# Reordering of the per-batch prologue across the tensor, scalar and vector engines (gate layer, dt chain, first query, key and gate work)

A Trainium2 kernel in raw Bass, reviewed for correctness before it was run.

## The reference

~~~python
import numpy as np
import jax
import jax.numpy as jnp
def _softmax(x, axis=-1):
    return jax.nn.softmax(x, axis=axis)
def _gelu(x):
    return jax.nn.gelu(x, approximate=True)
def _silu(x):
    return jax.nn.silu(x)
def _sigmoid(x):
    return jax.nn.sigmoid(x)
def _layernorm(x, axis=-1, eps=1e-05):
    m = jnp.mean(x, axis=axis, keepdims=True)
    v = jnp.var(x, axis=axis, keepdims=True)
    return (x - m) / jnp.sqrt(v + eps)
def _scatter_add(tgt, idx, src, axis=0):
    return tgt.at[idx].add(src)
def _segment_sum(src, seg, n):
    return jax.ops.segment_sum(src, seg, n)
kernel_name = 'mk_recurrent_d1_jaxref_r8_0b3c7f'
def setup_inputs(seed: int=0):
    np.random.seed(seed)
    _w = jnp.asarray
    def _L0_attn_setup():
        import jax, jax.numpy as jnp
        import numpy as np
        from jax import lax
        H, KVH, D, CHUNK = (32, 8, 128, 128)
        ROPE_THETA = 10000.0
        RMS_EPS = 1e-05
        def _rope_tables(L):
            inv_freq = 1.0 / ROPE_THETA ** (jnp.arange(0, D, 2, dtype=jnp.float32) / D)
            ang = jnp.arange(L, dtype=jnp.float32)[:, None] * inv_freq
            cos = jnp.concatenate([jnp.cos(ang), jnp.cos(ang)], axis=-1)[:, None, :]
            sin = jnp.concatenate([jnp.sin(ang), jnp.sin(ang)], axis=-1)[:, None, :]
            return (cos, sin)
        def _apply_rope(x, cos, sin):
            half = D // 2
            rot = jnp.concatenate([-x[..., half:], x[..., :half]], axis=-1)
            return x * cos + rot * sin
        key = jax.random.key(seed)
        ks = jax.random.split(key, 10)
        B, L, HID = (1, 512, 512)
        s = lambda fan: 1.0 / np.sqrt(fan)
        return {'hidden_states': jax.random.normal(ks[0], (B, L, HID), jnp.float32), 'Wq': jax.random.normal(ks[1], (H * D, HID), jnp.float32) * s(HID), 'Wk': jax.random.normal(ks[2], (KVH * D, HID), jnp.float32) * s(HID), 'Wv': jax.random.normal(ks[3], (KVH * D, HID), jnp.float32) * s(HID), 'Wo': jax.random.normal(ks[4], (HID, H * D), jnp.float32) * s(H * D), 'Wg': jax.random.normal(ks[5], (H * D, HID), jnp.float32) * (s(HID) * 2 ** (-2.5)), 'Win': jax.random.normal(ks[6], (H, HID), jnp.float32) * s(HID), 'dt_bias': jnp.zeros((H,), jnp.float32), 'A_log_bias': jnp.log(jax.random.uniform(ks[7], (H,), jnp.float32, 1.0, 16.0)), 'gnorm_w': jnp.ones((D,), jnp.float32)}
    _L0_attn_in = _L0_attn_setup()
    def _L0_ffn_setup():
        import jax, jax.numpy as jnp
        import numpy as np
        B, T, D_IN, D_OUT = (8, 256, 512, 512)
        N_LORAS, RANK = (16, 32)
        SCALING = 1.0
        key = jax.random.key(seed)
        ks = jax.random.split(key, 8)
        std = 1.0 / D_IN ** 0.5
        x = jax.random.normal(ks[0], (B, T, D_IN), dtype=jnp.float32)
        idx = jax.random.randint(ks[1], (B,), 0, N_LORAS)
        gate = jax.nn.one_hot(idx, N_LORAS, dtype=jnp.float32)
        kernel = jax.random.normal(ks[2], (D_IN, D_OUT), dtype=jnp.float32) * std
        bias = jnp.zeros((D_OUT,), dtype=jnp.float32)
        lora_A = jax.random.normal(ks[3], (N_LORAS, RANK, D_IN), dtype=jnp.float32) * std
        lora_B = jax.random.normal(ks[4], (N_LORAS, D_OUT, RANK), dtype=jnp.float32) * 0.01
        lora_A_shared = jax.random.normal(ks[5], (RANK, D_IN), dtype=jnp.float32) * std
        lora_B_shared = jax.random.normal(ks[6], (D_OUT, RANK), dtype=jnp.float32) * 0.01
        return {'x': x, 'gate': gate, 'kernel': kernel, 'bias': bias, 'lora_A': lora_A, 'lora_B': lora_B, 'lora_A_shared': lora_A_shared, 'lora_B_shared': lora_B_shared}
    _L0_ffn_in = _L0_ffn_setup()
    _d = {'L0_attn_hidden_states': _L0_attn_in['hidden_states'], 'L0_attn_Wq': _L0_attn_in['Wq'], 'L0_attn_Wk': _L0_attn_in['Wk'], 'L0_attn_Wv': _L0_attn_in['Wv'], 'L0_attn_Wo': _L0_attn_in['Wo'], 'L0_attn_Wg': _L0_attn_in['Wg'], 'L0_attn_Win': _L0_attn_in['Win'], 'L0_attn_dt_bias': _L0_attn_in['dt_bias'], 'L0_attn_A_log_bias': _L0_attn_in['A_log_bias'], 'L0_attn_gnorm_w': _L0_attn_in['gnorm_w'], 'L0_ffn_gate': _L0_ffn_in['gate'], 'L0_ffn_kernel': _L0_ffn_in['kernel'], 'L0_ffn_bias': _L0_ffn_in['bias'], 'L0_ffn_lora_A': _L0_ffn_in['lora_A'], 'L0_ffn_lora_B': _L0_ffn_in['lora_B'], 'L0_ffn_lora_A_shared': _L0_ffn_in['lora_A_shared'], 'L0_ffn_lora_B_shared': _L0_ffn_in['lora_B_shared']}
    _x0 = _d['L0_attn_hidden_states']
    _d['L0_attn_hidden_states'] = jax.random.normal(jax.random.fold_in(jax.random.key(seed), 1), (2, 1024, 512), dtype=_x0.dtype)
    del _x0
    return _d
def reference(L0_attn_hidden_states, L0_attn_Wq, L0_attn_Wk, L0_attn_Wv, L0_attn_Wo, L0_attn_Wg, L0_attn_Win, L0_attn_dt_bias, L0_attn_A_log_bias, L0_attn_gnorm_w, L0_ffn_gate, L0_ffn_kernel, L0_ffn_bias, L0_ffn_lora_A, L0_ffn_lora_B, L0_ffn_lora_A_shared, L0_ffn_lora_B_shared):
    def _L0_attn_ref(hidden_states, Wq, Wk, Wv, Wo, Wg, Win, dt_bias, A_log_bias, gnorm_w):
        import jax, jax.numpy as jnp
        import numpy as np
        from jax import lax
        H, KVH, D, CHUNK = (32, 8, 128, 128)
        ROPE_THETA = 10000.0
        RMS_EPS = 1e-05
        def _rope_tables(L):
            inv_freq = 1.0 / ROPE_THETA ** (jnp.arange(0, D, 2, dtype=jnp.float32) / D)
            ang = jnp.arange(L, dtype=jnp.float32)[:, None] * inv_freq
            cos = jnp.concatenate([jnp.cos(ang), jnp.cos(ang)], axis=-1)[:, None, :]
            sin = jnp.concatenate([jnp.sin(ang), jnp.sin(ang)], axis=-1)[:, None, :]
            return (cos, sin)
        def _apply_rope(x, cos, sin):
            half = D // 2
            rot = jnp.concatenate([-x[..., half:], x[..., :half]], axis=-1)
            return x * cos + rot * sin
        B, L, HID = hidden_states.shape
        NC = L // CHUNK
        q = (hidden_states @ Wq.T).reshape(B, L, H, D)
        k = (hidden_states @ Wk.T).reshape(B, L, KVH, D)
        v = (hidden_states @ Wv.T).reshape(B, L, KVH, D)
        cos, sin = _rope_tables(L)
        q = _apply_rope(q, cos, sin)
        k = _apply_rope(k, cos, sin)
        k = jnp.repeat(k, H // KVH, axis=2)
        v = jnp.repeat(v, H // KVH, axis=2)
        dt = jax.nn.softplus(hidden_states @ Win.T + dt_bias)
        A = -jnp.exp(A_log_bias)
        g = dt * A
        def chunked(t):
            return t.transpose(0, 2, 1, 3).reshape(B, H, NC, CHUNK, D)
        qc, kc = (chunked(q), chunked(k))
        xc = chunked(v * dt[..., None])
        gc = g.transpose(0, 2, 1).reshape(B, H, NC, CHUNK)
        G = jnp.cumsum(gc, axis=-1)
        scores = jnp.einsum('bhnid,bhnjd->bhnij', qc, kc)
        idx = jnp.arange(CHUNK)
        causal = idx[:, None] >= idx[None, :]
        decay = jnp.where(causal, jnp.exp(G[..., :, None] - G[..., None, :]), 0.0)
        y_intra = jnp.einsum('bhnij,bhnjd->bhnid', scores * decay, xc)
        Glast = G[..., -1:]
        k_dec = kc * jnp.exp(Glast - G)[..., None]
        cstates = jnp.einsum('bhnjd,bhnje->bhnde', k_dec, xc)
        chunk_decay = jnp.exp(G[..., -1])
        def step(state, inp):
            dec, cs = inp
            return (state * dec + cs, state)
        init = jnp.zeros((B, H, D, D), hidden_states.dtype)
        _, prev = lax.scan(step, init, (chunk_decay.transpose(2, 0, 1)[..., None, None], cstates.transpose(2, 0, 1, 3, 4)))
        prev = prev.transpose(1, 2, 0, 3, 4)
        y_inter = jnp.einsum('bhnid,bhnde->bhnie', qc * jnp.exp(G)[..., None], prev)
        y = (y_intra + y_inter).reshape(B, H, L, D).transpose(0, 2, 1, 3)
        rms = jnp.sqrt(jnp.mean(jnp.square(y), axis=-1, keepdims=True) + RMS_EPS)
        y = y / rms * gnorm_w
        gate = (hidden_states @ Wg.T).reshape(B, L, H, D)
        y = y * (gate * jax.nn.sigmoid(gate))
        return y.reshape(B, L, H * D) @ Wo.T
    def _L0_ffn_ref(x, gate, kernel, bias, lora_A, lora_B, lora_A_shared, lora_B_shared):
        import jax, jax.numpy as jnp
        import numpy as np
        B, T, D_IN, D_OUT = (8, 256, 512, 512)
        N_LORAS, RANK = (16, 32)
        SCALING = 1.0
        base_out = jnp.matmul(x, kernel) + bias
        b = gate.shape[0]
        x_flat = x.reshape(b, -1, x.shape[-1])
        A_eff = jnp.einsum('bn,nri->bri', gate, lora_A)
        B_eff = jnp.einsum('bn,nor->bor', gate, lora_B)
        Ax = jnp.einsum('bri,bti->btr', A_eff, x_flat)
        delta_flat = jnp.einsum('bor,btr->bto', B_eff, Ax)
        Ax_s = jnp.einsum('ri,bti->btr', lora_A_shared, x_flat)
        delta_flat = delta_flat + jnp.einsum('or,btr->bto', lora_B_shared, Ax_s)
        delta = delta_flat.reshape(x.shape[:-1] + (kernel.shape[-1],))
        return base_out + (SCALING * delta).astype(base_out.dtype)
    x = L0_attn_hidden_states
    xn = _layernorm(x, axis=-1)
    s = _L0_attn_ref(xn, L0_attn_Wq, L0_attn_Wk, L0_attn_Wv, L0_attn_Wo, L0_attn_Wg, L0_attn_Win, L0_attn_dt_bias, L0_attn_A_log_bias, L0_attn_gnorm_w)
    g = _silu(_L0_ffn_ref(xn, L0_ffn_gate, L0_ffn_kernel, L0_ffn_bias, L0_ffn_lora_A, L0_ffn_lora_B, L0_ffn_lora_A_shared, L0_ffn_lora_B_shared))
    x = x + s * g
    return x
_drawn_inputs = setup_inputs
def setup_inputs(seed=0):
    import zlib
    import numpy as np
    out = dict(_drawn_inputs(seed))
    spreads = {'L0_attn_dt_bias': (0.0, 0.8), 'L0_attn_gnorm_w': (1.0, 0.6), 'L0_ffn_bias': (0.0, 2.0)}
    factors = {'L0_attn_Win': 3.073,
     'L0_attn_A_log_bias': 3.915,
     'L0_ffn_gate': 8.0,
     'L0_ffn_lora_A': 8.0,
     'L0_ffn_lora_B': 8.0,
     'L0_ffn_lora_A_shared': 29.087,
     'L0_ffn_lora_B_shared': 29.144,
     'L0_ffn_kernel': 8.0}
    for name, (base, spread) in spreads.items():
        noise = np.random.default_rng([zlib.crc32(name.encode()), seed]).standard_normal(out[name].shape)
        drawn = base * np.exp(spread * noise) if base else spread * noise
        out[name] = jnp.asarray(drawn.astype(out[name].dtype))
    for name, factor in factors.items():
        out[name] = (out[name] * factor).astype(out[name].dtype)
    return out
~~~

## The kernel before

This version passed the check below.

Parts that the change does not touch are left out, as marked.

~~~python
from contextlib import ExitStack
import numpy as np
import concourse.bass as bass
from concourse import mybir
from concourse.alu_op_type import AluOpType as ALU
ACT = mybir.ActivationFunctionType
F32 = mybir.dt.float32
F32R = mybir.dt.float32r
P = 128
BATCH, SEQ, HID = 2, 1024, 512
HEADS, GROUPS, D = 32, 8, 128
R = HEADS // GROUPS
KT = HID // P
C = 128
CH = SEQ // C
UNIT = 512
CU = UNIT // C
STEPS = GROUPS * CH
NLORA, RANK = 16, 32
LB = 4
NT = NLORA * RANK // P
KERN = 4
QGKV, WO = 10, 4
SLABS = QGKV + WO
STREAM = KERN + GROUPS * SLABS
RING = 4
SLOT = [m % RING for m in range(SLABS)]
PER_GROUP = [SLOT.count(r) for r in range(RING)]
USES = [1 + len(range(r, QGKV, RING)) + PER_GROUP[r] * (GROUPS - 1) + 1 for r in range(RING)]
BACK = [2, 2, 6, 6] + [RING] * (SLABS - RING)
LN_EPS = 1e-5
RMS_EPS = 1e-5
G_MIN = -43.0
FILL = -1e30
# ... lines 35 to 38 left out
def build(nc, x, wstream, kern, win, lora_a, lora_b, shared_a, shared_b, gate, dt_bias, a_log, gnorm,
          bias, cos_t, sin_t, cos_n, sin_n, consts, out):
    ctx = ExitStack()
    with ctx:
        def sb(name, cols, dt=F32, rows=P):
            return ctx.enter_context(nc.sbuf_tensor(name, [rows, cols], dt))
        def sem(name):
            return ctx.enter_context(nc.semaphore(name))
        gl_dram = nc.dram_tensor("gate_layer", (BATCH * SEQ, HID), F32, kind="Internal").ap()
        cum_dram = nc.dram_tensor("decay_rows", (BATCH * 2 * P, C), F32, kind="Internal").ap()
# ... lines 49 to 52 left out
        wl = sb("wl", SLABS * 512, F32R)
        raw = sb("raw", RING * 512)
        q32 = sb("q32", 2 * R * UNIT)
        s32 = sb("s32", 2 * R * UNIT)
# ... lines 57 to 96 left out
        pS, pY, pZ, pC, pO, pQ, pG, pK = [
            ctx.enter_context(nc.psum_tensor(n, [P, 512], F32))
# ... lines 99 to 112 left out
        NEG, W = range(2)
        DT, CD = range(2)
# ... lines 115 to 135 left out
        SK, SA, SB, SX = QGKV, 8, 4, 2
# ... lines 137 to 140 left out
        tables_in = sem("tables_in")
        raw_in = [sem(f"raw_in{i}") for i in range(RING)]
        gb_in = [sem(f"gb_in{i}") for i in range(2)]
        fin_in = [sem(f"fin_in{i}") for i in range(CH)]
        cum_out = sem("cum_out")
        gl_out = [sem(f"gl_out{i}") for i in range(2)]
        gl_late = sem("gl_late")
        out_out = [sem(f"out_out{i}") for i in range(2)]
# ... lines 149 to 155 left out
        (a_vsh, a_sh, a_wh, a_eg, a_dec, a_qh, a_y2, a_y2h, a_v, a_vh, a_knh, a_ln, a_r, a_kth, a_yh,
         a_e, a_u, a_sg) = act_sems = [sem("act_" + n) for n in act_names]
        dve_names = ("scal", "negg", "s_decayed", "vs_lo", "s_lo", "rope", "w_lo", "acc", "krope", "k32",
                     "v_lo", "kn_lo", "state", "kt_lo", "ysq_lo", "ygated", "gclamp")
        (v_scal, v_neg, v_sf, v_vsl, v_sl, v_rope, v_wl, v_acc, v_kr, v_k, v_vl, v_knl, v_st,
# ... lines 161 to 165 left out
        p0 = {n: sem("p0_" + n) for n in (
            "win_hi", "win_lo", "shared_hi", "ash_lo", "shared_lo", "mix", "logits", "logits_sb", "logits_t", "a_eff", "b_eff", "ab_hi", "ab_lo",
            "z", "abs", "u", "w", "ln_w", "d", "rd", "lr", "lru", "tiny", "soft", "dt", "exp_a", "g",
            "cum", "cum_sb", "neg_cum", "last", "rows_sb", "chunk_decay", "rest", "exp_rest", "w_state")}
        ax_pe, ax_hi, ax_lo, gl_pe, gl_z, gl_c, gl_e, gl_u, gl_s, gl_g = [
            sem("gl_" + n) for n in ("ax", "ax_hi", "ax_lo", "pe", "z", "clamp", "exp", "ln", "sigm", "gated")]
        fin_m, fin_a, fin_early = sem("fin_mul"), sem("fin_add"), sem("fin_add_early")
# ... lines 173 to 188 left out
        GL_OUT = (CH - 2) // 2 * 16
# ... lines 190 to 209 left out
        def credit(eng, sems):
            for s_ in sems:
                eng.sem_inc(s_, 1)
        @block.sync
        def _(sp):
# ... lines 215 to 231 left out
            def steps(b, g, last):
                T = b * STEPS + g * CH
                N = b * STREAM + KERN + g * SLABS + QGKV
# ... lines 235 to 244 left out
            with sp.Fori(0, BATCH) as b:
# ... lines 246 to 248 left out
                for i in range(4):
                    x_tile(i)
                for s_, value in (
                        (v_st, after(b * STEPS - 1)), (pe_cs, after(b * STEPS - 1)),
                        (pe_s, after(b * STEPS - 1)),
                        (fin_early, after(b * CU - 1)),
                        (out_safe[0], after(b - 1))):
                    sp.wait_ge(s_, value)
                    sp.sem_inc(passed, 1)
                for dst, src in (
# ... lines 259 to 271 left out
                def gate_layer_out(tiles):
                    for i in tiles:
                        sp.wait_ge(gl_g, after(b * CH + i))
                        sp.dma_start(gl_dram[bass.ds((b * CH + i) * P, P), :], gl_res[i]
                                     ).then_inc(gl_out[i % 2] if i < CH - 2 else gl_late, 16)
                def first_load(pairs):
                    for m, k in pairs:
                        slab_load(b * STREAM + KERN + m, m % RING, RING, wstream[k * P:(k + 1) * P, :])
                order = prologue_order()
                first_load(order[0:4])
                gate_layer_out(range(CH - 2))
                first_load(order[4:8])
                sp.wait_ge(p0["rows_sb"], b + 1)
                for k in range(2):
# ... lines 286 to 291 left out
                decay_rows(0, b * STEPS, b * (CH * GROUPS))
                first_load(order[8:10])
                steps(b, 0, False)
                with sp.Fori(1, GROUPS - 1) as g:
                    steps(b, g, False)
                steps(b, GROUPS - 1, True)
                for s_ in gl_out:
                    sp.wait_ge(s_, (b + 1) * GL_OUT)
                    sp.sem_inc(passed, 1)
                sp.wait_ge(gl_late, (b + 1) * 32)
                sp.sem_inc(passed, 1)
                for half in range(2):
# ... lines 304 to 308 left out
                    tile_back(b, range(half * CU, (half + 1) * CU))
            for s_ in out_safe:
                sp.wait_ge(s_, after(BATCH - 1))
        @block.tensor
        def _(pe):
            credit(pe, pe_sems + [ln_tr, ax_pe, gl_pe])
            def mm(o, l, r, start, stop):
                return nc.tensor.matmul(o, l, r, start=start, stop=stop)
# ... lines 317 to 342 left out
            def keys_values(c, tile, n):
# ... lines 344 to 351 left out
                last.then_inc(pe_kv, 1)
            def key_transpose(c):
                pe.wait_ge(v_k, after(c)); pe.wait_ge(a_v, after(c))
                nc.tensor.transpose(pK[:, 256:384], k32[:, :], ident).then_inc(pe_kt, 1)
# ... lines 356 to 390 left out
            def steps(b, g, first, last):
                T = b * STEPS + g * CH
                N = b * STREAM + KERN + g * SLABS + QGKV
                for s in range(CH):
# ... lines 395 to 411 left out
                    if not (last and s == CH - 1):
                        key_transpose(t + 1)
                    if first and s == 0:
                        sum_squares(t)
# ... lines 416 to 419 left out
            with pe.Fori(0, BATCH) as b:
                pe.wait_ge(cst_in, 2 * 16)
                pe.wait_ge(ones_done, 1)
                def x_transpose(i):
# ... lines 424 to 430 left out
                    last.then_inc(ln_tr, 1)
                def logits(half):
                    if half == 0:
                        pe.wait_ge(p0["win_lo"], b + 1)
                    pe.wait_ge(ln_xl, after(b * CH + half * CU + CU - 1))
                    for kt in range(KT):
                        cols = slice(kt * HEADS, (kt + 1) * HEADS)
                        tok = slice(half * UNIT, (half + 1) * UNIT)
                        last = mm3([pQ, pG][half][0:HEADS, :], knh[:, cols], knl[:, cols], xh_v[:, kt, tok],
                                   xl_v[:, kt, tok], kt == 0, kt == KT - 1)
                    last.then_inc(p0["logits"], 1)
                def lora_matrices():
                    pe.wait_ge(lora_in, (b + 1) * 32)
# ... lines 444 to 452 left out
                def lora_rows(q):
# ... lines 454 to 465 left out
                    last.then_inc(ax_pe, 1)
                def gate_layer(i):
                    gate_layer_kernel(i)
                    gate_layer_lora(i)
                def gate_layer_kernel(i):
                    n = b * CH + i
                    if i == 0:
                        pe.wait_ge(v_wl, after(b * STREAM + KERN - 1))
                    if i >= 2:
                        pe.wait_ge(gl_z, after(n - 2))
                    tok = slice(i * C, (i + 1) * C)
                    bank = gl_bank[i % 2]
                    for kt in range(KT):
                        w = slice((SK + kt) * 512, (SK + kt + 1) * 512)
                        mm3(bank[:, :], xh_v[:, kt, tok], xl_v[:, kt, tok], wh[:, w], wl[:, w], kt == 0, False)
                def gate_layer_lora(i):
                    bank = gl_bank[i % 2]
                    pe.wait_ge(ax_lo, after(b * LB + i // 2))
                    a = slice(SX * 512 + i * C, SX * 512 + (i + 1) * C)
                    w = slice((SB + i // 2) * 512, (SB + i // 2 + 1) * 512)
                    mm3(bank[:, :], wh[0:64, a], wl[0:64, a], wh[0:64, w], wl[0:64, w], False, True
                        ).then_inc(gl_pe, 1)
                x_transpose(0)
                x_transpose(1)
                x_transpose(2)
                x_transpose(3)
                lora_matrices()
                gate_layer_kernel(0)
                gate_layer_kernel(1)
                x_transpose(4)
                x_transpose(5)
                lora_rows(0)
                gate_layer_lora(0)
                gate_layer_lora(1)
                logits(0)
                x_transpose(6)
                lora_rows(1)
                gate_layer(2)
                gate_layer(3)
                x_transpose(7)
                lora_rows(2)
                gate_layer(4)
                logits(1)
                gate_layer(5)
                pe.wait_ge(p0["logits_sb"], b + 1)
                pe.sem_inc(passed, 1)
                for c in range(CH):
                    last = nc.tensor.transpose(pQ[:, c * HEADS:(c + 1) * HEADS],
                                               dtT[c // CU][:, (c % CU) * C:(c % CU + 1) * C],
                                               ident[0:HEADS, 0:HEADS])
                last.then_inc(p0["logits_t"], 1)
                lora_rows(3)
                gate_layer(6)
                gate_layer(7)
                pe.wait_ge(p0["g"], b + 1)
                mm(pC[:, 0:256], tri, gb[:, 512:768], True, True).then_inc(p0["cum"], 1)
                base, P0 = b * STREAM + KERN, b * STEPS
                pe.wait_ge(gl_z, after(b * CH + CH - 2))
                keys_values(P0, 0, base + nth(9))
                pe.wait_ge(p0["cum_sb"], b + 1)
                mm(pY[:, 0:256], sel, k_cum, True, True)
                for k in range(2):
                    last = nc.tensor.transpose(pS[:, k * P:(k + 1) * P], k_cum[:, k * P:(k + 1) * P], ident)
                last.then_inc(p0["last"], 1)
                for h in range(R):
                    queries(P0 + h, h, 0, base + nth(2 * h))
                    gates(P0 + h, h, 0, base + nth(2 * h + 1))
                    if h == 0:
                        key_transpose(P0)
                steps(b, 0, True, False)
                with pe.Fori(1, GROUPS - 1) as g:
                    steps(b, g, False, False)
                steps(b, GROUPS - 1, False, True)
        @block.scalar
        def _(act):
            credit(act, act_sems + [ln_lnv, ln_rstd, ln_xh, ax_hi, gl_e, gl_u, gl_s])
            act.preload_act_table_set("natural_log_exp_and_others")
            act.wait_ge(cst_in, 2 * 16)
            nc.scalar.activation(ones_r[:, :], ones, ACT.Copy).then_inc(ones_done, 1)
            def f(o, i, func, **kw):
                return nc.scalar.activation(o, i, func, **kw)
            def w_hi_at(n, slot, loaded, k, scale=1.0):
                act.wait_ge(raw_in[slot], loaded)
                f(slab(wh, k), raw[:, slot * 512:(slot + 1) * 512], ACT.Copy, scale=scale).then_inc(a_wh, 1)
            def w_hi_first(b, base, m, k):
                w_hi_at(base + m, m % RING, 16 * (b * USES[m % RING] + 2 + m // RING), k)
            def w_hi(b, g, N, m, k):
                slot = SLOT[m]
                nth = [j for j in range(SLABS) if SLOT[j] == slot].index(m)
                before = 1 + len(range(slot, QGKV, RING))
                w_hi_at(N + m, slot, 16 * (b * USES[slot] + before + g * PER_GROUP[slot] + nth + 1), k,
                        gnc[:, 0:1] if m < WO else 1.0)
            def state_values(t, s):
                act.wait_ge(a_v, after(t))
                act.wait_ge(pe_cs, after(t - 1))
                for h in range(R):
                    last = f(vsh[:, h * D:(h + 1) * D], v32, ACT.Copy, scale=ahead_v[:, W, s, h:h + 1])
                last.then_inc(a_vsh, 1)
            def scores_hi(t):
                act.wait_ge(v_sf, after(t))
                act.wait_ge(pe_ss, after(t - 1))
                f(sh[:, :], dec[:, :], ACT.Copy).then_inc(a_sh, 1)
            def exp_cum(c, par, T):
                act.wait_ge(gb_in[par % 2], 8 * T + 16 * (par // 2 + 1))
                act.wait_ge(g_qe, after(c - 1))
                f(eg[:, :], gb[:, (par % 2) * 512:(par % 2 + 1) * 512], ACT.Exp).then_inc(a_eg, 1)
            def decay(c, cc):
                act.wait_ge(g_mask, after(c))
# ... lines 574 to 611 left out
            def sigmoid(pre, sig, sems, k, ready, free):
                e_, u_, s_ = sems
                act.wait_ge(ready, after(k))
                if free is not None:
# ... lines 616 to 619 left out
                act.wait_ge(u_, after(k))
                f(sig[:, :], sig[:, :], ACT.Exp, scale=-1.0).then_inc(s_, 1)
            def gate_sigmoid(p):
                sigmoid(gcb, sg, (a_e, a_u, a_sg), p, v_gc, (g_silu, p - 1))
            def next_decay(c, par, T, b, g):
# ... lines 625 to 628 left out
            def steps(b, g, first, last):
                T = b * STEPS + g * CH
                N = b * STREAM + KERN + g * SLABS + QGKV
                for s in range(CH):
# ... lines 633 to 636 left out
                    if not (last and s > CU):
                        gate_sigmoid(t + CU - 1)
                    if nxt and last and s > CU:
                        q_hi(t + 1, (s + 1) % CH)
# ... lines 641 to 672 left out
            with act.Fori(0, BATCH) as b:
                act.wait_ge(cst_in, 2 * 16)
                act.wait_ge(p0_const, 1)
                base, P0 = b * STREAM + KERN, b * STEPS
                def tile_rstd(i):
                    n = b * CH + i
# ... lines 679 to 681 left out
                    f(rstd[:, i % 2:i % 2 + 1], rstd[:, i % 2:i % 2 + 1], ACT.Exp, scale=-0.5).then_inc(ln_rstd, 1)
                def tile_sigmoid(i):
                    n = b * CH + i
                    sigmoid(gl_pre[i % 2], gl_sig[i % 2], (gl_e, gl_u, gl_s), n, gl_c,
                            (gl_g, n - 2) if i >= 2 else None)
                def rows_hi(q):
                    act.wait_ge(ax_pe, after(b * LB + q))
                    f(wh[0:64, SX * 512 + q * 256:SX * 512 + (q + 1) * 256], [pC, pZ][q % 2][0:64, 0:256],
                      ACT.Copy).then_inc(ax_hi, 1)
                tile_rstd(0)
                tile_rstd(1)
                x_hi(f, act, b, 0)
                tile_rstd(2)
                x_hi(f, act, b, 1)
                tile_rstd(3)
                x_hi(f, act, b, 2)
                x_hi(f, act, b, 3)
                act.wait_ge(small_in, (b + 1) * 128)
                f(a_shared(wh), ash_all, ACT.Copy)
                f(b_shared(wh), bsh_all, ACT.Copy).then_inc(p0["shared_hi"], 1)
                f(knh[:, :], win32, ACT.Copy).then_inc(p0["win_hi"], 1)
                act.wait_ge(pe_o, after(P0 - 1))
                for k in range(KERN):
                    w_hi_at(b * STREAM + k, k, USES[k] * 16 * b + 16, SK + k)
                tile_rstd(4)
                tile_rstd(5)
                act.wait_ge(p0["a_eff"], b + 1)
                f(a_cat(wh)[:, :, 0:RANK], pQ[:, :].rearrange("p (m r) -> p m r", r=RANK), ACT.Copy)
                act.wait_ge(p0["b_eff"], b + 1)
                for q in range(LB):
                    last = f(wh[0:RANK, (SB + q) * 512:(SB + q + 1) * 512], pG[q * RANK:(q + 1) * RANK, :],
                             ACT.Copy)
                last.then_inc(p0["ab_hi"], 1)
                x_hi(f, act, b, 4)
                x_hi(f, act, b, 5)
                rows_hi(0)
                tile_rstd(6)
                tile_rstd(7)
                tile_sigmoid(0)
                tile_sigmoid(1)
                x_hi(f, act, b, 6)
                rows_hi(1)
                tile_sigmoid(2)
                x_hi(f, act, b, 7)
                rows_hi(2)
                tile_sigmoid(3)
                order = prologue_order()
                for m, k in order[0:2]:
                    w_hi_first(b, base, m, k)
                tile_sigmoid(4)
                act.wait_ge(p0["logits"], 2 * b + 2)
                act.wait_ge(out_safe[1], after(b - 1))
                act.sem_inc(passed, 1)
                for half in range(2):
                    last = f(dtT[half], [pQ, pG][half][0:HEADS, :], ACT.Copy)
                last.then_inc(p0["logits_sb"], 1)
                tile_sigmoid(5)
                rows_hi(3)
                for m, k in order[2:4]:
                    w_hi_first(b, base, m, k)
                act.wait_ge(p0["z"], b + 1)
                f(soft[1], soft[0], ACT.Abs).then_inc(p0["abs"], 1)
                act.wait_ge(p0["abs"], b + 1)
                f(eg[:, 0:256], soft[1], ACT.Exp, scale=-1.0).then_inc(p0["u"], 1)
                f(expA, expA, ACT.Exp).then_inc(p0["exp_a"], 1)
                act.wait_ge(p0["w"], b + 1)
                f(soft[2], eg[:, 256:512], ACT.Ln).then_inc(p0["ln_w"], 1)
                act.wait_ge(p0["cum"], b + 1)
                f(k_cum, pC[:, 0:256], ACT.Copy).then_inc(p0["cum_sb"], 1)
                tile_sigmoid(6)
                tile_sigmoid(7)
                for m, k in order[4:6]:
                    w_hi_first(b, base, m, k)
                act.wait_ge(p0["last"], b + 1)
                f(eg[:, 0:256], pS[:, 0:256], ACT.Copy).then_inc(p0["rows_sb"], 1)
                f(cd_all, pY[:, 0:256], ACT.Exp).then_inc(p0["chunk_decay"], 1)
                act.wait_ge(p0["g"], b + 1)
                values(P0)
                values_hi(P0)
                act.wait_ge(p0["rest"], b + 1)
                f(rest, rest, ACT.Exp).then_inc(p0["exp_rest"], 1)
                keys_hi(P0)
                for m, k in order[6:8]:
                    w_hi_first(b, base, m, k)
                gate_sigmoid(P0)
                keys_t_hi(P0)
                act.wait_ge(cum_out, (b + 1) * 32)
                exp_cum(P0, 0, P0)
                act.wait_ge(v_neg, after(b * GROUPS))
                state_values(P0, 0)
                gate_sigmoid(P0 + 1)
                for m, k in order[8:10]:
                    w_hi_first(b, base, m, k)
                gate_sigmoid(P0 + 2)
                act.wait_ge(g_q, after(P0 + CU - 1))
                q_hi(P0, 0)
                decay(P0, 0)
                steps(b, 0, True, False)
                with act.Fori(1, GROUPS - 1) as g:
                    steps(b, g, False, False)
                steps(b, GROUPS - 1, False, True)
        @block.vector
        def _(dve):
            credit(dve, dve_sems + [ln_stat, ln_mv, ln_xn, ln_xl, ax_lo, gl_z, gl_c, fin_early])
            dve.sem_inc(fin_m, 1 + CH)
            tt = nc.vector.tensor_tensor
            stt = nc.vector.scalar_tensor_tensor
            def minus(o, whole, hi):
                return tt(o, whole, hi.bitcast(F32), ALU.subtract)
            def w_lo(n, slot, k, scale=None):
                dve.wait_ge(a_wh, after(n))
                src = raw[:, slot * 512:(slot + 1) * 512]
                if scale is None:
                    minus(slab(wl, k), src, slab(wh, k)).then_inc(v_wl, 1)
                else:
                    stt(out=slab(wl, k), in0=src, scalar=scale, in1=slab(wh, k).bitcast(F32),
                        op0=ALU.mult, op1=ALU.subtract).then_inc(v_wl, 1)
            def decayed_scores(t, s):
                dve.wait_ge(pe_s, after(t)); dve.wait_ge(a_dec, after(t))
                for h in range(R):
                    c = slice(h * C, (h + 1) * C)
                    last = stt(out=dec[:, c], in0=pS[:, c], scalar=scal_v[:, DT, s, h:h + 1], in1=dec[:, c],
                               op0=ALU.mult, op1=ALU.mult)
                last.then_inc(v_sf, 1)
            def state_values_lo(t, s):
                dve.wait_ge(a_vsh, after(t))
                for h in range(R):
                    c = slice(h * D, (h + 1) * D)
                    last = stt(out=vsl[:, c], in0=v32, scalar=ahead_v[:, W, s, h:h + 1],
                               in1=vsh[:, c].bitcast(F32), op0=ALU.mult, op1=ALU.subtract)
                last.then_inc(v_vsl, 1)
            def scores_lo(t):
                dve.wait_ge(a_sh, after(t)); dve.wait_ge(v_sf, after(t))
                minus(sl[:, :], dec[:, :], sh[:, :]).then_inc(v_sl, 1)
            def rope(p, usb):
                dve.wait_ge(pe_q, after(p))
                dve.wait_ge(g_q, after(p - 1))
# ... lines 819 to 858 left out
            def gated(t):
                dve.wait_ge(g_t, after(t))
                tt(yw[:, :], pY[:, :], yw[:, :], ALU.mult).then_inc(v_yg, 1)
            def gate_clamp(p):
                dve.wait_ge(pe_g, after(p))
                dve.wait_ge(g_silu, after(p - 1))
# ... lines 865 to 876 left out
            def steps(b, g, first, last):
                T = b * STEPS + g * CH
                N = b * STREAM + KERN + g * SLABS + QGKV
                for s in range(CH):
# ... lines 881 to 898 left out
                    if s == 1:
                        for k, m in o_late:
                            w_lo(N + m, SLOT[m], k, gnc[:, 0:1])
                    if not (last and s >= CU):
                        rope(t + CU, 1 if s < CU else 0)
                    if nxt:
                        key_rope(t + 1, (s + 1) % CH)
# ... lines 906 to 909 left out
                    for k, m in new:
                        w_lo(N + m, SLOT[m], k, gnc[:, 0:1] if m < WO else None)
                    if not (first and s == 0):
                        accumulate(t - 1, (s - 1) % CH, first)
# ... lines 914 to 918 left out
                    if not (last and s >= CU):
                        gate_clamp(t + CU)
            nc.vector.memset(eps_ln, LN_EPS)
            nc.vector.memset(eps_rms, RMS_EPS).then_inc(p0_const, 1)
            with dve.Fori(0, BATCH) as b:
# ... lines 924 to 938 left out
                def normalise(i):
# ... lines 940 to 944 left out
                    nc.vector.tensor_scalar(xn[i % 2], xt[i], mv[:, i % 2, 0:1], rstd[:, i % 2:i % 2 + 1],
                                            ALU.subtract, ALU.mult).then_inc(ln_xn, 1)
                def rows_lo(q):
                    dve.wait_ge(ax_hi, after(b * LB + q))
                    c = slice(SX * 512 + q * 256, SX * 512 + (q + 1) * 256)
                    minus(wl[0:64, c], [pC, pZ][q % 2][0:64, 0:256], wh[0:64, c]).then_inc(ax_lo, 1)
                def pre_silu(i):
                    n = b * CH + i
                    dve.wait_ge(gl_pe, after(n))
                    if i >= 2:
                        dve.wait_ge(gl_g, after(n - 2))
# ... lines 956 to 958 left out
                                            ).then_inc(gl_c, 1)
                statistics(0)
                statistics(1)
                normalise(0)
                normalise(1)
                statistics(2)
                x_lo(0)
                normalise(2)
                statistics(3)
                x_lo(1)
                normalise(3)
                x_lo(2)
                dve.wait_ge(small_in, (b + 1) * 128)
                for t in range(NT):
                    last = tt(mix[:, t, :].rearrange("p (b r) -> p b r", r=RANK),
                              gateP[:, t, :].unsqueeze(2).to_broadcast([P, LB, RANK]),
                              delta.unsqueeze(1).to_broadcast([P, LB, RANK]), ALU.mult)
                last.then_inc(p0["mix"], 1)
                dve.wait_ge(p0["win_hi"], b + 1)
                minus(knl[:, :], win32, knh[:, :]).then_inc(p0["win_lo"], 1)
                x_lo(3)
                for k in range(KERN):
                    w_lo(b * STREAM + k, k, SK + k)
                statistics(4)
                normalise(4)
                statistics(5)
                normalise(5)
                dve.wait_ge(p0["ab_hi"], b + 1)
                minus(a_cat(wl)[:, :, 0:RANK], pQ[:, :].rearrange("p (m r) -> p m r", r=RANK),
                      a_cat(wh)[:, :, 0:RANK])
                for q in range(LB):
                    c = slice((SB + q) * 512, (SB + q + 1) * 512)
                    last = minus(wl[0:RANK, c], pG[q * RANK:(q + 1) * RANK, :], wh[0:RANK, c])
                last.then_inc(p0["ab_lo"], 1)
                x_lo(4)
                x_lo(5)
                rows_lo(0)
                statistics(6)
                normalise(6)
                statistics(7)
                normalise(7)
                pre_silu(0)
                pre_silu(1)
                x_lo(6)
                rows_lo(1)
                pre_silu(2)
                x_lo(7)
                rows_lo(2)
                pre_silu(3)
                dve.wait_ge(ln_xn, after(b * CH + CH - 1))
                nc.vector.memset(acc[:, (CH - 1) * 512:CH * 512], 0.0)
                base, P0 = b * STREAM + KERN, b * STEPS
                order = prologue_order()
                for m_, k in order[0:2]:
                    w_lo(base + m_, m_ % RING, k)
                pre_silu(4)
                pre_silu(5)
                dve.wait_ge(p0["logits_t"], b + 1)
                z, u, w1, lnw, d, m = (soft[0], eg[:, 0:256], eg[:, 256:512], soft[2],
                                       gb[:, 0:256], gb[:, 256:512])
                tt(z.rearrange("p (c h) -> p c h", c=CH), pQ[:, 0:256].rearrange("p (c h) -> p c h", c=CH),
                   dtbB.unsqueeze(1).to_broadcast([P, CH, HEADS]), ALU.add).then_inc(p0["z"], 1)
                rows_lo(3)
                for m_, k in order[2:4]:
                    w_lo(base + m_, m_ % RING, k)
                dve.wait_ge(p0["u"], b + 1)
                nc.vector.tensor_scalar(w1, u, 1.0, None, ALU.add).then_inc(p0["w"], 1)
                dve.wait_ge(p0["w"], b + 1)
                nc.vector.tensor_scalar(d, w1, -1.0, 2.0 ** -25, ALU.add, ALU.max).then_inc(p0["d"], 1)
                stt(out=m, in0=w1, scalar=1.0, in1=u, op0=ALU.is_equal, op1=ALU.mult).then_inc(p0["tiny"], 1)
                dve.wait_ge(p0["d"], b + 1)
                nc.vector.reciprocal(d, d).then_inc(p0["rd"], 1)
                dve.wait_ge(p0["rd"], b + 1); dve.wait_ge(p0["ln_w"], b + 1)
                tt(d, d, lnw, ALU.mult).then_inc(p0["lr"], 1)
                dve.wait_ge(p0["lr"], b + 1)
                tt(d, d, u, ALU.mult).then_inc(p0["lru"], 1)
                dve.wait_ge(p0["lru"], b + 1); dve.wait_ge(p0["tiny"], b + 1)
                tt(d, d, m, ALU.add).then_inc(p0["soft"], 1)
                dve.wait_ge(p0["soft"], b + 1)
                dt = dt_all
                stt(out=dt, in0=z, scalar=0.0, in1=d, op0=ALU.max, op1=ALU.add).then_inc(p0["dt"], 1)
                dve.wait_ge(p0["dt"], b + 1); dve.wait_ge(p0["exp_a"], b + 1)
                stt(out=gb[:, 512:768].rearrange("p (c h) -> p c h", c=CH),
                    in0=dt.rearrange("p (c h) -> p c h", c=CH), scalar=-1.0,
                    in1=expA.unsqueeze(1).to_broadcast([P, CH, HEADS]), op0=ALU.mult, op1=ALU.mult
                    ).then_inc(p0["g"], 1)
                pre_silu(6)
                pre_silu(7)
                dve.wait_ge(p0["cum_sb"], b + 1)
                nc.vector.tensor_scalar(neg_all, k_cum, -1.0, None, ALU.mult
                                        ).then_inc(p0["neg_cum"], 1)
                for m_, k in order[4:6]:
                    w_lo(base + m_, m_ % RING, k)
                dve.wait_ge(p0["last"], b + 1); dve.wait_ge(p0["chunk_decay"], b + 1)
                tt(rest, pY[:, 0:256], k_cum, ALU.subtract).then_inc(p0["rest"], 1)
                dve.wait_ge(tables_in, 4 * 16)
                key_rope(P0, 0)
                values_lo(P0)
                dve.wait_ge(p0["exp_rest"], b + 1)
                tt(w_all, rest, dt, ALU.mult).then_inc(p0["w_state"], 1)
                dve.wait_ge(p0["neg_cum"], b + 1); dve.wait_ge(p0["w_state"], b + 1)
                dve.wait_ge(p0["chunk_decay"], b + 1)
                dve.wait_ge(a_dec, after(P0 - 1)); dve.wait_ge(v_vsl, after(P0 - 1))
                scalars(ahead, 0, b, 0, v_neg)
                keys_lo(P0)
                for s_ in gl_out:
                    dve.wait_ge(s_, (b + 1) * GL_OUT)
                rope(P0, 0)
                dve.wait_ge(gl_g, after(b * CH + CH - 2))
                gate_clamp(P0)
                for m_, k in order[6:8]:
                    w_lo(base + m_, m_ % RING, k)
                keys_t_lo(P0)
                rope(P0 + 1, 0)
                gate_clamp(P0 + 1)
                for m_, k in order[8:10]:
                    w_lo(base + m_, m_ % RING, k)
                rope(P0 + 2, 0)
                gate_clamp(P0 + 2)
                rope(P0 + 3, 0)
                gate_clamp(P0 + 3)
                steps(b, 0, True, False)
                with dve.Fori(1, GROUPS - 1) as g:
                    steps(b, g, False, False)
                steps(b, GROUPS - 1, False, True)
                for i in range(CU, CH):
                    if i == CH - 1:
                        accumulate(b * STEPS + STEPS - 1, i, False)
                    product(b, i)
        @block.gpsimd
        def _(pool):
            credit(pool, pool_sems + [gl_g, fin_a] + out_safe)
            tt = nc.gpsimd.tensor_tensor
            def mask(c, par, T):
                pool.wait_ge(gb_in[par % 2], 8 * T + 16 * (par // 2 + 1))
                pool.wait_ge(a_sh, after(c - 1)); pool.wait_ge(v_sl, after(c - 1))
                pool.sem_inc(passed, 1)
                nc.gpsimd.affine_select(
                    out=dec[:, :], in_=gb[:, (par % 2) * 512:(par % 2 + 1) * 512], compare_op=ALU.is_ge,
                    fill=FILL, base=0, pattern=[[0, R], [1, C]], channel_multiplier=-1).then_inc(g_mask, 1)
            def q_sum(p, par, h):
                pool.wait_ge(v_rope, after(p))
                tt(q_v[:, par, h, :], tq[:, :], tr[:, :], ALU.add).then_inc(g_q, 1)
            def q_lo(c, s):
                pool.wait_ge(a_qh, after(c))
                pool.wait_ge(pe_s, after(c - 1))
                tt(heads(ql[:, :]), chunk_of(q_v, s), heads(qh[:, :]).bitcast(F32), ALU.subtract
                   ).then_inc(g_ql, 1)
            def q_decayed(c, s):
                pool.wait_ge(a_eg, after(c)); pool.wait_ge(g_ql, after(c))
                q = chunk_of(q_v, s)
                tt(q, q, heads(eg[:, :]), ALU.mult).then_inc(g_qe, 1)
            def gated_rms(t, s):
                pool.wait_ge(a_r, after(t))
                tt(heads(yw[:, :]), heads(yw[:, :]), chunk_of(s_v, s), ALU.mult).then_inc(g_t, 1)
            def y_lo(t):
                pool.wait_ge(a_yh, after(t))
# ... lines 1116 to 1126 left out
            def steps(b, g, last):
                T = b * STEPS + g * CH
# ... lines 1129 to 1157 left out
            with pool.Fori(0, BATCH) as b:
# ... lines 1159 to 1163 left out
                for i in range(CH):
# ... lines 1165 to 1167 left out
                    if 2 <= i < CH - 2:
                        pool.wait_ge(gl_out[i % 2], b * GL_OUT + i // 2 * 16)
                    tt(gl_res[i], gl_pre[i % 2][:, :], gl_sig[i % 2][:, :], ALU.mult).then_inc(gl_g, 1)
                P0 = b * STEPS
                pool.wait_ge(gl_g, after(b * CH + CH - 1))
                mask(P0, 0, P0)
                for s_ in out_safe:
                    pool.wait_ge(s_, after(b - 1))
                    pool.sem_inc(passed, 1)
                for h in range(R):
# ... lines 1178 to 1197 left out
def kernel(**inputs):
# ... lines 1199 to 1239 left out
    for name, v in arrays.items():
        maps[name] = np.ascontiguousarray(v)
        args.append(nc.dram_tensor(name, maps[name].shape, F32, kind="ExternalInput").ap())
    out = nc.dram_tensor("out", (BATCH * SEQ, HID), F32, kind="ExternalOutput").ap()
# ... lines 1244 to 1247 left out
~~~

## The change

The change shortens the prologue of each batch by starting the softplus and decay chain sooner. The second `logits` half and the transposes of the logits move ahead of gate-layer tiles 4 and 5 respectively, and the scalar and vector engines defer tile 5, `rows_hi(3)`/`rows_lo(3)` and two weight slabs until after that chain. The first query rope now runs before the decay remainder and the key rope, so that the tensor engine can start the second head's queries before `key_transpose(P0)`. An explicit wait on `gl_pe` replaces the ordering that slabs `order[4:6]` used to get from `tile_sigmoid(7)`.

~~~diff
--- before.py
+++ after.py
@@ -503,18 +503,18 @@
                 gate_layer(2)
                 gate_layer(3)
                 x_transpose(7)
                 lora_rows(2)
+                logits(1)
                 gate_layer(4)
-                logits(1)
-                gate_layer(5)
                 pe.wait_ge(p0["logits_sb"], b + 1)
                 pe.sem_inc(passed, 1)
                 for c in range(CH):
                     last = nc.tensor.transpose(pQ[:, c * HEADS:(c + 1) * HEADS],
                                                dtT[c // CU][:, (c % CU) * C:(c % CU + 1) * C],
                                                ident[0:HEADS, 0:HEADS])
                 last.then_inc(p0["logits_t"], 1)
+                gate_layer(5)
                 lora_rows(3)
                 gate_layer(6)
                 gate_layer(7)
                 pe.wait_ge(p0["g"], b + 1)
@@ -528,11 +528,11 @@
                     last = nc.tensor.transpose(pS[:, k * P:(k + 1) * P], k_cum[:, k * P:(k + 1) * P], ident)
                 last.then_inc(p0["last"], 1)
                 for h in range(R):
                     queries(P0 + h, h, 0, base + nth(2 * h))
+                    if h == 1:
+                        key_transpose(P0)
                     gates(P0 + h, h, 0, base + nth(2 * h + 1))
-                    if h == 0:
-                        key_transpose(P0)
                 steps(b, 0, True, False)
                 with pe.Fori(1, GROUPS - 1) as g:
                     steps(b, g, False, False)
                 steps(b, GROUPS - 1, False, True)
@@ -727,32 +727,33 @@
                 tile_sigmoid(3)
                 order = prologue_order()
                 for m, k in order[0:2]:
                     w_hi_first(b, base, m, k)
-                tile_sigmoid(4)
                 act.wait_ge(p0["logits"], 2 * b + 2)
                 act.wait_ge(out_safe[1], after(b - 1))
                 act.sem_inc(passed, 1)
                 for half in range(2):
                     last = f(dtT[half], [pQ, pG][half][0:HEADS, :], ACT.Copy)
                 last.then_inc(p0["logits_sb"], 1)
-                tile_sigmoid(5)
-                rows_hi(3)
-                for m, k in order[2:4]:
-                    w_hi_first(b, base, m, k)
+                tile_sigmoid(4)
                 act.wait_ge(p0["z"], b + 1)
                 f(soft[1], soft[0], ACT.Abs).then_inc(p0["abs"], 1)
                 act.wait_ge(p0["abs"], b + 1)
                 f(eg[:, 0:256], soft[1], ACT.Exp, scale=-1.0).then_inc(p0["u"], 1)
                 f(expA, expA, ACT.Exp).then_inc(p0["exp_a"], 1)
                 act.wait_ge(p0["w"], b + 1)
                 f(soft[2], eg[:, 256:512], ACT.Ln).then_inc(p0["ln_w"], 1)
+                tile_sigmoid(5)
+                rows_hi(3)
+                for m, k in order[2:4]:
+                    w_hi_first(b, base, m, k)
                 act.wait_ge(p0["cum"], b + 1)
                 f(k_cum, pC[:, 0:256], ACT.Copy).then_inc(p0["cum_sb"], 1)
+                act.wait_ge(gl_pe, after(b * CH + CH - 1))
+                for m, k in order[4:6]:
+                    w_hi_first(b, base, m, k)
                 tile_sigmoid(6)
                 tile_sigmoid(7)
-                for m, k in order[4:6]:
-                    w_hi_first(b, base, m, k)
                 act.wait_ge(p0["last"], b + 1)
                 f(eg[:, 0:256], pS[:, 0:256], ACT.Copy).then_inc(p0["rows_sb"], 1)
                 f(cd_all, pY[:, 0:256], ACT.Exp).then_inc(p0["chunk_decay"], 1)
                 act.wait_ge(p0["g"], b + 1)
@@ -768,11 +769,11 @@
                 act.wait_ge(cum_out, (b + 1) * 32)
                 exp_cum(P0, 0, P0)
                 act.wait_ge(v_neg, after(b * GROUPS))
                 state_values(P0, 0)
-                gate_sigmoid(P0 + 1)
                 for m, k in order[8:10]:
                     w_hi_first(b, base, m, k)
+                gate_sigmoid(P0 + 1)
                 gate_sigmoid(P0 + 2)
                 act.wait_ge(g_q, after(P0 + CU - 1))
                 q_hi(P0, 0)
                 decay(P0, 0)
@@ -994,12 +995,12 @@
                 x_lo(5)
                 rows_lo(0)
                 statistics(6)
                 normalise(6)
+                pre_silu(0)
+                pre_silu(1)
                 statistics(7)
                 normalise(7)
-                pre_silu(0)
-                pre_silu(1)
                 x_lo(6)
                 rows_lo(1)
                 pre_silu(2)
                 x_lo(7)
@@ -1011,17 +1012,13 @@
                 order = prologue_order()
                 for m_, k in order[0:2]:
                     w_lo(base + m_, m_ % RING, k)
                 pre_silu(4)
-                pre_silu(5)
                 dve.wait_ge(p0["logits_t"], b + 1)
                 z, u, w1, lnw, d, m = (soft[0], eg[:, 0:256], eg[:, 256:512], soft[2],
                                        gb[:, 0:256], gb[:, 256:512])
                 tt(z.rearrange("p (c h) -> p c h", c=CH), pQ[:, 0:256].rearrange("p (c h) -> p c h", c=CH),
                    dtbB.unsqueeze(1).to_broadcast([P, CH, HEADS]), ALU.add).then_inc(p0["z"], 1)
-                rows_lo(3)
-                for m_, k in order[2:4]:
-                    w_lo(base + m_, m_ % RING, k)
                 dve.wait_ge(p0["u"], b + 1)
                 nc.vector.tensor_scalar(w1, u, 1.0, None, ALU.add).then_inc(p0["w"], 1)
                 dve.wait_ge(p0["w"], b + 1)
                 nc.vector.tensor_scalar(d, w1, -1.0, 2.0 ** -25, ALU.add, ALU.max).then_inc(p0["d"], 1)
@@ -1041,15 +1038,22 @@
                 stt(out=gb[:, 512:768].rearrange("p (c h) -> p c h", c=CH),
                     in0=dt.rearrange("p (c h) -> p c h", c=CH), scalar=-1.0,
                     in1=expA.unsqueeze(1).to_broadcast([P, CH, HEADS]), op0=ALU.mult, op1=ALU.mult
                     ).then_inc(p0["g"], 1)
+                pre_silu(5)
+                rows_lo(3)
+                for m_, k in order[2:4]:
+                    w_lo(base + m_, m_ % RING, k)
                 pre_silu(6)
                 pre_silu(7)
                 dve.wait_ge(p0["cum_sb"], b + 1)
                 nc.vector.tensor_scalar(neg_all, k_cum, -1.0, None, ALU.mult
                                         ).then_inc(p0["neg_cum"], 1)
                 for m_, k in order[4:6]:
                     w_lo(base + m_, m_ % RING, k)
+                for s_ in gl_out:
+                    dve.wait_ge(s_, (b + 1) * GL_OUT)
+                rope(P0, 0)
                 dve.wait_ge(p0["last"], b + 1); dve.wait_ge(p0["chunk_decay"], b + 1)
                 tt(rest, pY[:, 0:256], k_cum, ALU.subtract).then_inc(p0["rest"], 1)
                 dve.wait_ge(tables_in, 4 * 16)
                 key_rope(P0, 0)
@@ -1060,20 +1064,17 @@
                 dve.wait_ge(p0["chunk_decay"], b + 1)
                 dve.wait_ge(a_dec, after(P0 - 1)); dve.wait_ge(v_vsl, after(P0 - 1))
                 scalars(ahead, 0, b, 0, v_neg)
                 keys_lo(P0)
-                for s_ in gl_out:
-                    dve.wait_ge(s_, (b + 1) * GL_OUT)
-                rope(P0, 0)
                 dve.wait_ge(gl_g, after(b * CH + CH - 2))
                 gate_clamp(P0)
                 for m_, k in order[6:8]:
                     w_lo(base + m_, m_ % RING, k)
                 keys_t_lo(P0)
                 rope(P0 + 1, 0)
-                gate_clamp(P0 + 1)
                 for m_, k in order[8:10]:
                     w_lo(base + m_, m_ % RING, k)
+                gate_clamp(P0 + 1)
                 rope(P0 + 2, 0)
                 gate_clamp(P0 + 2)
                 rope(P0 + 3, 0)
                 gate_clamp(P0 + 3)
~~~

## The check

The check is the build for the chip, then a run in the instruction-level simulator with its race detector on. The run must end, and the outputs must be finite and agree with the reference within bounds. The ways it can end:

A. it passes
B. a data race: two accesses to the same memory (SBUF, PSUM or DRAM) that nothing orders, a PSUM bank conflict among them
C. a semaphore race: a wait that different increments can meet, or an increment or clear that is not ordered with a wait and can change what the wait sees
D. deadlock or hang: instructions wait on each other for ever, whether the build finds the cycle, the simulator stops, or the run times out
E. NaN or inf turns up in an output or on the way
F. wrong values: finite, but they differ from the reference by more than the check allows
G. a read of memory that was never written or still holds another tile's data, or an access out of bounds
H. the build refuses the kernel: no space, an operand or instruction that the hardware rules do not allow, or a check of the builder such as low-precision accumulation
I. the chip stops the program with an error

## The review, before the run

**Cycles between the engines.**
- ACT now waits for `p0["logits"]` at `2 * b + 2` before `tile_sigmoid(4)`. PE issues `logits(1)` right after `lora_rows(2)`, and needs only `x_lo(7)`, which DVE runs before `rows_lo(2)`. Safe.
- PE waits for `logits_sb` after `gate_layer(4)`. ACT produces it before it needs `gl_c` of tile 4. Safe.
- DVE runs z through g, then `pre_silu(5)`. ACT supplies abs, u, exp_a and ln_w before `tile_sigmoid(5)`, and PE issues `gate_layer(5)` right after `logits_t`. Safe.
- `rows_hi(3)` follows `tile_sigmoid(5)`, which needs `pre_silu(5)`, and DVE runs that before `rows_lo(3)`. `gate_layer(6)` then gets `ax_lo`. Safe.
- `rope(P0, 0)` needs `pe_q(P0)`. Before it, PE needs g, `gl_z` of tile 6, `cum_sb` and slabs from the first six. All of these precede rope on DVE, or come from ACT without needing it. Safe.
- `queries(P0 + 1)` now precedes `key_transpose(P0)`. Its slab is among the first eight, since the old `rope(P0 + 1, 0)` already ran before `order[8:10]`. ACT and DVE handle `order[6:8]` before `keys_t_hi`/`keys_t_lo`. Safe.
- `order[8:10]` before `gate_clamp(P0 + 1)` on DVE matches `order[8:10]` before `gate_sigmoid(P0 + 1)` on ACT. Safe.

**Slab reuse.** `order[4:6]` no longer follows `tile_sigmoid(7)`. `act.wait_ge(gl_pe, after(b * CH + CH - 1))` covers the PE reads of the LoRA slabs. Through PE's own `ax_lo` wait it also covers DVE's last read in `rows_lo(3)`. `order[2:4]` still follows `rows_hi(3)` on both engines.

**Counts.** Each `gl_out` semaphore gets three increments of 16 per batch, which is `GL_OUT` = 48. SP's `gate_layer_out(range(CH - 2))` needs `gl_g` of tiles 0 to 5, all available before the moved wait. `gl_pe` is incremented only by PE, so the new ACT wait is unambiguous.

**PSUM.** The transposes into `pQ` still follow `logits_sb`. `queries(P0)` still follows g, hence DVE's read of z. `gate_layer(5)` uses a gate-layer bank. `key_transpose` still waits on `v_k` and `a_v` before writing `pK`.

**Early `pre_silu(0)` and `pre_silu(1)`.** They need only `gate_layer_lora(0)` and `gate_layer_lora(1)`, which precede `x_transpose(6)`. The old order already left these writes unordered with `x_transpose(6)`, so an alias with `xn` is unlikely.

**Least trusted: the rope tables.** The kernel has four tables, `cos_t`, `sin_t`, `cos_n` and `sin_n`. That matches the one visible table wait, `dve.wait_ge(tables_in, 4 * 16)`: four DMAs of 16.

Before the change, DVE executed that wait, then `key_rope(P0, 0)`, and only much later `rope(P0, 0)`. After it, `rope(P0, 0)` stands before `dve.wait_ge(p0["last"], b + 1)`, while the table wait is still just in front of `key_rope(P0, 0)`.

On trip b = 0 the query rope therefore reads its cosine and sine tables before DVE has observed the completion of their DMAs. The visible waits of `rope` are `pe_q` and `g_q`; `rope` adds the `gl_out` waits just above it. All of these come from PE, Pool and the DMAs that write the gate layer out. None carries the completion of a table load.

Completion of later weight or x loads does not help. The Trainium skill's page "DMA: Bandwidth & Descriptors" says that DMAs are not ordered by sharing an engine or queue, and that only the full completion semaphore shows the data landed. The kernel agrees, with separate semaphores per ring slot and per output parity.

In simulated time the tables have probably landed long before, so the values should be right and finite. A race detector asks for an ordering, and none is visible. On trip 1 the wait from trip 0 covers it. A table wait in the hidden body of `rope`, or an earlier hidden one, would close this, and the old placement at first use argues against both.

**Numerics.** The arithmetic is unchanged; only its order across engines moves.

Chances: A 13%, B 76%, C 2%, D 4%, E 1%, F 1%, G 2%, H 1%, I 0%.

Forecast: B

## The result

The version failed with a data race.

~~~text
RaceCondition: Single-core race (core 0)
READ(cosT) without proper synchronization with prior op WRITE(cosT) that updates tables_in to 48, but this READ only waited on tables_in >= 0. The prior op is SDMA packets on SWDGE queue 0 (qPoolDynamic) engines 0,1,2,3,4,5,6,7,8,9,10,11,12,13,14,15 (#2 on engine 0).
Prior Instruction I-7241 :  PL DMACopy out=[dt.float32@cosT_set:[[1024, 128], [1, 1024]]] in=[dt.float32@cos_t_set:[[1024, 128], [1, 1024]]] queue=qPoolDynamic mode=Copy oob_is_err=True cce_op=AluOpType.bypass single_packet=False ant_dge_precooked=False  update:S[tables_in]+=16
Current Instruction I-5670 : DVE TensorTensor wait:S[pool_qsum]>=R[DVE_tmp_5667] out=[dt.float32@tq_set:[[512, 128], [1, 512]]] in=[dt.float32@pQ_set:[[512, 128], [1, 512]], dt.float32@cosT_set:[[1024, 128], [1, 512]]] op=AluOpType.mult 
~~~

## The repair

A later version passed the same check. Against the failing version:

~~~diff
--- before.py
+++ after.py
@@ -1046,22 +1046,22 @@
                 pre_silu(6)
                 pre_silu(7)
                 dve.wait_ge(p0["cum_sb"], b + 1)
                 nc.vector.tensor_scalar(neg_all, k_cum, -1.0, None, ALU.mult
                                         ).then_inc(p0["neg_cum"], 1)
                 for m_, k in order[4:6]:
                     w_lo(base + m_, m_ % RING, k)
                 for s_ in gl_out:
                     dve.wait_ge(s_, (b + 1) * GL_OUT)
+                dve.wait_ge(tables_in, 4 * 16)
                 rope(P0, 0)
                 dve.wait_ge(p0["last"], b + 1); dve.wait_ge(p0["chunk_decay"], b + 1)
                 tt(rest, pY[:, 0:256], k_cum, ALU.subtract).then_inc(p0["rest"], 1)
-                dve.wait_ge(tables_in, 4 * 16)
                 key_rope(P0, 0)
                 values_lo(P0)
                 dve.wait_ge(p0["exp_rest"], b + 1)
                 tt(w_all, rest, dt, ALU.mult).then_inc(p0["w_state"], 1)
                 dve.wait_ge(p0["neg_cum"], b + 1); dve.wait_ge(p0["w_state"], b + 1)
                 dve.wait_ge(p0["chunk_decay"], b + 1)
                 dve.wait_ge(a_dec, after(P0 - 1)); dve.wait_ge(v_vsl, after(P0 - 1))
                 scalars(ahead, 0, b, 0, v_neg)
                 keys_lo(P0)
~~~

## Which parts matter

Each of these was run through the same check:

- only the part of the repair at lines 1055 to 1055 (from `rope(P0, 0)`) of the failing version: passed the check
- only the part of the repair at lines 1058 to 1058 (from `dve.wait_ge(tables_in, 4 * 16)`) of the failing version: failed with a data race, as before

## Why

**The fault.** The change moved one reader of the rotary tables ahead of the only visible wait on the vector engine that covers their loads. In the version before, the vector engine ran this in each batch:

- `dve.wait_ge(tables_in, 4 * 16)`
- `key_rope(P0, 0)`, then `keys_lo(P0)` and the `gl_out` waits
- `rope(P0, 0)`

The wait was written for `key_rope`, but it also covered every later reader on that engine, `rope(P0, 0)` included. The change put the `gl_out` waits and `rope(P0, 0)` before `dve.wait_ge(p0["last"], b + 1)`, and left the table wait below that, in front of `key_rope(P0, 0)`.

**How the message arises.** The current instruction is a DVE `TensorTensor` that multiplies `pQ_set` by `cosT_set` into `tq_set`, which is work of `rope`. The prior one is a `PL DMACopy` that writes `cosT_set` from `cos_t_set` and brings `tables_in` to 48. The detector reports that the read `only waited on tables_in >= 0`, so the vector engine had not yet waited on this semaphore at all.

That places the read in the trip b = 0. From the first `key_rope(P0, 0)` on, the vector engine has passed a wait for 4 * 16 = 64, and nothing printed clears `tables_in`.

The waits printed for `rope(P0, 0)` are on `pe_q`, on `g_q` (the `pool_qsum` of the message) and on the two `gl_out` semaphores. They speak of the query matmuls, the Pool engine's query sums and the stores of the gate layer. The table was loaded through the Pool queue, `qPoolDynamic`, but a Pool instruction's semaphore does not by itself say when a DMA started from that queue has landed. The count of `tables_in` says that.

**Why the value is 64.** The tool shows the cosine load raising the semaphore to 48, while the code waits for 64. Several loads share this semaphore, so the full total is the value that means all of them have landed.

**The repair.** It adds `dve.wait_ge(tables_in, 4 * 16)` directly before `rope(P0, 0)` and removes the same line from before `key_rope(P0, 0)`. The runs of its parts separate the two:

- The added line alone, with the old wait still in place further down, passed.
- Removing the old line alone failed with a data race, as before.

So the added wait is the whole cure. It orders the read after the write, which is a real ordering and not a way to quiet the detector. The deletion is tidying: once the engine has waited before `rope(P0, 0)`, the second wait for the same value adds nothing. The early place of `rope(P0, 0)` is kept.

The other reorderings on the tensor, scalar and vector engines appear unchanged in the version that passed, so none of them breaks this check.

**Not settled.** The run stopped at the cosine table. Whether other table reads in `rope(P0, 0)` would have been reported next was not run. The simulated time between the table's landing and the read is not shown either.

## On a chip

It could do harm: the page "DMA: Bandwidth & Descriptors" of the Trainium skill says that only the full completion count shows that the data has landed, and the vector engine did not wait for it. If the cosine table were late, the first rope of the trip b = 0 would multiply by stale bytes and give wrong query values without any error. Nothing shown measures how late the load would have to be, and the large amount of work ahead of `rope(P0, 0)` may hide the fault in most runs.

## The review in hindsight

The forecast and the cause were both right. The deciding step was to ask what each moved reader had inherited from its old position: "After it, `rope(P0, 0)` stands before `dve.wait_ge(p0["last"], b + 1)`, while the table wait is still just in front of `key_rope(P0, 0)`." The review then listed the waits that rope still had, found that "None carries the completion of a table load", and limited the fault to the trip b = 0. The message bears out the missing wait, down to `tables_in >= 0`, and the trip b = 0 follows from it.

It also kept apart data that has probably landed and data that is ordered, which is why it chose a race over wrong values. No real flaw shows. It left open that a wait in the lines not printed might close the gap, and the run shows that none did.

## What to carry to other kernels

When an instruction moves earlier on its engine, list every wait it used to stand behind, including waits written for another reader, and check that each one is still ahead of it or is not needed. One-time loads deserve special care, because a single wait at the first use silently covers later uses on the same engine until a new first use appears. Test the first trip of the loop by itself, since later trips inherit the wait. A semaphore from the engine that issued a DMA does not by itself stand in for that DMA's completion count.
